# A change to a kernel

A Trainium2 kernel in Tile. Each change is traced through the code before it is run; then its result is given, and at the end why.

## The inputs

From the reference program:

~~~python
kernel_name = 'mk_conv_seq_d2_conv_nchw512_101b3e'
~~~

The reference program's inputs, by name, type and shape:

~~~text
x: float32 [8, 512, 32, 32]
L0_conv_gn_w: float32 [512]
L0_conv_gn_b: float32 [512]
L0_conv_qkv_w: float32 [1536, 512]
L0_conv_qkv_b: float32 [1536]
L0_conv_proj_w: float32 [512, 512]
L0_conv_proj_b: float32 [512]
L1_conv_wq: float32 [512, 512]
L1_conv_wk: float32 [512, 512]
L1_conv_wv: float32 [512, 512]
L1_conv_wo: float32 [512, 512]
L1_conv_ln_w: float32 [512]
L1_conv_ln_b: float32 [512]
~~~

## The kernel

This version passes the check below.

~~~python
from contextlib import ExitStack
import concourse.bass as bass
import concourse.tile as tile
from concourse import mybir
from concourse.bass import ts
from concourse.masks import make_identity, make_lower_triangular
from concourse._compat import with_exitstack
F32 = mybir.dt.float32
BF16 = mybir.dt.bfloat16
AF = mybir.ActivationFunctionType
ALU = mybir.AluOpType
AX = mybir.AxisListType
PSUM = bass.MemoryType.PSUM
DRAM = bass.MemoryType.DRAM
P = 128
B = 8
C = 512
N = 1024
CT = C // P
NB = N // P
NH = 2
HALF = N // NH
HEADS = 8
HD = 64
NPAIR = HEADS // 2
GROUP = 16
TOP = 256
RT = TOP // P
GN_EPS = 1e-5
LN_EPS = 1e-5
QK_SCALE = HD ** -0.5
SEL_SCALE = C ** -0.5
CLIP = 80.0
XT = 4
ET = mybir.EngineType
ORDERED = {ET.PE, ET.DVE, ET.Activation, ET.Pool}
F32_MAX = 3.4028234663852886e38
SLOT = """
take- sc0+ sc1+ spread inv- empty0 keep1+ fill1 keep0+ sub1 sub0 val6- exp1 sc2+ max1+
exp0 sc3+ sub3 div- empty1 sub7 sub4 fill2 keep2+ max3+ exp3 val0 max2+ val1 exp7 exp4
add1 add3 keep3+ add4 sub5 val3 sc4+ sc5+ empty2 fill3 exp5 val7 add7 empty3 sub2 keep5+
val5 max4+ val4 max5+ sub6 fill4 keep4+ empty4 add5 exp2 sc6+ max6+ exp6 sc7+ add2 keep6+
max7+ add6 keep7+ fill0+ turn+ den neg+ val2
"""
BATCH = """
vkeep6- square1 inv-- put4 put2 holder- add3--- keep1 square2 back4--- att0-- att1-- who-
row6 put1 row0 add4--- row7 keep0 back7--- square0 row3 keep6 attk0-- put0 square3 vo0 row5
vput7- square6 getx- vput4- attk1-- keep3 square7 square5 add7--- vput5- back6--- keep7
finite vo1 attput-- add6--- vput0- vkeep0 keep5 spread1 spread0 selt1- fetch1-- imp1 imp0
count2 fetch0-- put6 selt0- count5 vo3 count7 vkeep1 selk1- selk0- qk1- count6 count3 qk0-
fetch5-- qk2- vput6- vput3- stats0- stats1- vput2- qk3- root0- stats2- root2- fetch2-- norm0-
vkeep3 put5 norm2- vput1- root1- vo4 vkeep4 stats3- fetch3-- norm1- vo2 root3- back0--
fetch6-- fetch4-- norm3- fetch7-- normt1- normt0- count4 vkeep2 add0-- put3 put7 back5--
normt2- normt3- scale2- scale3- row4+ add5-- back1-- scale1- count0 back2-- vo5 scale0-
count1 square4+ keep4+ place score0- score1- clip- back3-- vo6 vkeep5 pick0 add1-- exp- vo7
getv- add2-- pick1 row2+ probt- vkeep7 row1+ probk- keep2+
"""
END = """
vput7-- put2- keep1- add3---- square1- att0--- put1- holder-- inv--- who-- row0- vkeep6--
back4---- square2- row6- attk0--- row3- back7---- add7---- att1--- square0- back6----
add4---- row7- keep0- put4- square6- row5- keep6- keep7- attk1--- vo1- vo0- vput0-- put0-
getx-- square3- square5- add6---- keep3- attput--- square7- fetch1--- keep5- finite- selt1--
spread0- spread1- vkeep1- imp1- vput5-- imp0- put6- selt0-- fetch6--- count5- fetch5---
selk0-- fetch3--- selk1-- vo3- qk0-- count7- vkeep0- count6- count3- qk1-- fetch0--- put5-
qk2-- stats1-- stats0-- root1-- fetch2--- vkeep3- back0--- root0-- vo4- qk3-- stats2--
count2- fetch4--- root2-- norm0-- vput0- norm1-- vkeep4- put3- add0--- stats3-- root3--
normt0-- vo2- vput2-- norm2-- vput4-- vput6-- normt1-- row4 scale1-- norm3-- normt2--
normt3-- vput1-- vkeep2- scale2-- scale0-- square4 keep4 fetch7--- scale3-- count1- vo5-
count0- score1-- back5--- score0-- put7- add5--- clip-- vput3-- vo6- count4- place- vo7-
vkeep5- exp-- pick0- vkeep7- back3--- row1 probt-- vkeep6- back1--- inv-- add1--- probk--
row2 keep1 square2 square1 back2--- getv-- put1 back4--- att0-- add3--- add2--- vput1- keep2
row7 pick1- row0 row3 row6 put4 holder- keep0 square7 square3 back7--- put2 keep7 attk0--
add4--- who- add7--- att1-- row5 getx- square5 vo0 keep3 square0 attk1-- attput-- fetch5--
fetch4-- square6 put0 vput5- vo1 back6--- fetch1-- finite keep6 selt1- selt0- keep5 spread0
vkeep0 spread1 imp0 imp1 selk0- add6--- selk1- vo3 vput7- vput3- count2 vkeep1 fetch2--
count5 fetch0-- fetch3-- fetch7-- put5 count3 qk0- stats0- qk1- root0- count7 qk2- stats1-
norm0- count6 root1- qk3- put3 vkeep3 stats2- stats3- vo2 vo4 put6 root2- root3- back0--
norm3- norm2- norm1- fetch6-- vkeep2 count0 add0-- normt2- back5-- vput4- vput6- vkeep4
normt1- normt3- scale2- vput4 normt0- add5-- scale3- scale1- vo5 scale0- score1- put7 vput2-
count1 count4 place back1-- pick1 score0- back2-- vo6 vkeep5 clip- add2-- pick0 vo7 holder
exp- probt- add1-- vput0 vkeep6 getv- vkeep7 probk- back3-- back4-- who back6-- att1- att0-
inv- back7-- attk0- attk1- vput2 getx add3-- selt0 add4-- attput- selk0 add7-- fetch0-
fetch7- selt1 selk1 vput6 fetch3- qk0 stats0 add6-- qk2 fetch1- qk1 root0 fetch2- stats2
root2 norm2 stats1 root1 qk3 fetch6- norm0 back0- stats3 vput7 norm1 normt1 root3 vput3 norm3
fetch4- vput1 normt2 fetch5- scale2 vput5 back1- normt3 scale3 normt0 scale1 scale0 add0-
add1- getv score0 score1 clip back4- back5- back3- exp back6- probt probk att0 inv att1 attk0
attk1 add4- attput add6- back7- fetch2 fetch3 fetch0 add5- fetch1 fetch4 back2 fetch6 add3-
add2 back2- back6 fetch7 back4 fetch5 add2- add6 add7- back0 back3 add0 add4 add3 back5 add5
back1 back7 add7 add1
"""
def in_order(text):
    steps = []
    for word in text.split():
        name = word.rstrip("+-")
        ahead = word.count("+") - word.count("-")
        kind = name.rstrip("0123456789")
        steps.append((kind, ahead, int(name[len(kind):] or 0)))
    return steps
@with_exitstack
def attention_then_topk_attention(
    ctx: ExitStack,
    tc: tile.TileContext,
    x: bass.AP,
    gn_w: bass.AP,
    gn_b: bass.AP,
    qkv_wT: bass.AP,
    qkv_b: bass.AP,
    v_b: bass.AP,
    proj_wT: bass.AP,
    proj_b: bass.AP,
    wqT: bass.AP,
    wkT: bass.AP,
    wvT: bass.AP,
    woT: bass.AP,
    ln_w: bass.AP,
    ln_b: bass.AP,
    out: bass.AP,
):
    nc = tc.nc
    const = ctx.enter_context(tc.tile_pool(name="const", bufs=1))
    dram = ctx.enter_context(tc.tile_pool(name="dram", bufs=1, space=DRAM))
    x1_dram = [dram.tile([P, CT, N], F32, tag=f"x1d{b}", name=f"x1d{b}") for b in range(B)]
    ident = const.tile([P, P], F32, tag="ident", name="ident")
    make_identity(nc, ident)
    def vector_of(src, cols, name):
        t = const.tile([P, cols], F32, tag=name, name=name)
        nc.scalar.dma_start(t, src)
        return t
    def rsqrt(pool, v, cols, eps, name):
        ve = pool.tile([P, cols], F32, tag="rs_ve", name=f"rs_ve_{name}")
        nc.vector.tensor_scalar_add(ve, v, eps)
        y = pool.tile([P, cols], F32, tag="rs_y", name=f"rs_y_{name}")
        nc.scalar.activation(y, ve, AF.Sqrt)
        nc.vector.reciprocal(y, y)
        t = pool.tile([P, cols], F32, tag="rs_t", name=f"rs_t_{name}")
        nc.vector.tensor_mul(t, y, y)
        nc.vector.tensor_mul(t, t, ve)
        nc.vector.tensor_scalar(t, t, -0.5, 1.5, ALU.mult, ALU.add)
        r = pool.tile([P, cols], F32, tag="rs_r", name=f"rs_r_{name}")
        nc.vector.tensor_mul(r, y, t)
        return r
    xp = ctx.enter_context(tc.tile_pool(name="xp", bufs=1))
    wide = ctx.enter_context(tc.tile_pool(name="wide", bufs=1))
    keep_pool = ctx.enter_context(tc.tile_pool(name="r1", bufs=2))
    x_dram = [dram.tile([N, C], F32, tag=f"sx{b}", name=f"sx{b}") for b in range(B)]
    v_dram = [dram.tile([N, C], F32, tag=f"sv{b}", name=f"sv{b}") for b in range(B)]
    a_dram = [dram.tile([TOP, C], F32, tag=f"sa{b}", name=f"sa{b}") for b in range(B)]
    lw = vector_of(ln_w, CT, "lw")
    lb = vector_of(ln_b, CT, "lb")
    before = const.tile([P, P], F32, tag="before", name="before")
    iota_f = const.tile([P, TOP], F32, tag="iota_f", name="iota_f")
    token = const.tile([P, NB, 2], BF16, tag="token", name="token")
    def constants():
        make_lower_triangular(nc, before, val=1.0, diag=False)
        nc.gpsimd.iota(
            iota_f, pattern=[[1, TOP]], base=0, channel_multiplier=0,
            allow_small_or_imprecise_dtypes=True,
        )
        part = const.tile([P, 2, NB], F32, tag="part", name="part")
        nc.gpsimd.iota(
            part[:, 0, :], pattern=[[0, NB]], base=0, channel_multiplier=1,
            allow_small_or_imprecise_dtypes=True,
        )
        nc.gpsimd.iota(
            part[:, 1, :], pattern=[[P, NB]], base=0, channel_multiplier=0,
            allow_small_or_imprecise_dtypes=True,
        )
        nc.vector.tensor_copy(token, part.rearrange("p k a -> p a k"))
    def load_x1(b):
        if b % 2:
            t = pools["x2"].tile([P, CT, N], F32, tag="x2", name=f"x1_{b}")
        else:
            t = xp.tile([P, CT, N], F32, tag="x1", name=f"x1_{b}")
        for c in range(CT):
            nc.sync.dma_start(t[:, c, :], x1_dram[b][:, c, :])
        x1[b] = t
    def load_layer1():
        t = wide.tile([P, CT, 3 * C], F32, tag="w3", name="w1")
        for i, (name, src) in enumerate((("q", wqT), ("k", wkT), ("vo", None))):
            w[name] = t[:, :, ts(i, C)]
        load_x1(0)
        for name, src in (("q", wqT), ("k", wkT)):
            nc.sync.dma_start(w[name], src.rearrange("(k p) o -> p k o", p=P))
    tiles, pools, x1, w = {}, {"r1": keep_pool}, {}, {}
    def bank(key):
        if key not in tiles:
            tiles[key] = pools["g"].tile(
                [P, C], F32, tag="g", name="b_" + "_".join(map(str, key))
            )
        return tiles[key]
    def get(pool, key, shape, tag, bufs, dtype=F32):
        if key not in tiles:
            name = "_".join(map(str, key))
            tiles[key] = pools[pool].tile(shape, dtype, tag=tag, name=name, bufs=bufs)
        return tiles[key]
    def row(b, j):
        pt = bank(("pt", b, j))
        for c in range(CT):
            nc.tensor.transpose(pt[:, ts(c, P)], x1[b][:, c, ts(j, P)], ident)
    def square(b, j):
        norm = get("r1", ("norm", b), [P, NB], "norm", 2)
        sq = keep_pool.tile([P, C], F32, tag="sq", name=f"sq_{b}_{j}", bufs=1)
        nc.scalar.activation(sq, tiles["pt", b, j], AF.Square, accum_out=norm[:, j : j + 1])
    def keep_row(b, j):
        nc.scalar.copy(get("r1", ("xT", b, j), [P, C], "xT", XT), tiles["pt", b, j])
    def put(b, j):
        nc.scalar.dma_start(x_dram[b][ts(j, P), :], tiles["xT", b, j])
    def finite(b, _):
        norm = tiles["norm", b]
        fin = keep_pool.tile([P, NB], F32, tag="fin", name=f"fin_{b}")
        nc.vector.tensor_scalar(fin, norm, 0.0, F32_MAX, ALU.max, ALU.min)
        col = get("r1", ("col", b), [P, NB], "col", 2)
        nc.vector.scalar_tensor_tensor(col, norm, F32_MAX, fin, ALU.is_le, ALU.mult)
    def spread_row(b, j):
        pi = bank(("pi", b, j))
        for i in range(NB // 2):
            nb = j * (NB // 2) + i
            nc.tensor.transpose(
                pi[:, ts(i, P)], tiles["col", b][:, nb : nb + 1].broadcast_to([P, P]), ident
            )
    def imp(b, j):
        t = get("rp", ("imp", b), [P, N], "imp", 1)
        nc.scalar.copy(t[:, ts(j, HALF)], tiles["pi", b, j])
    def count(b, j):
        cnt = get("r1", ("count", b), [P, 3, NB], "count", 2)
        imps = tiles["imp", b]
        mine = tiles["col", b][:, j : j + 1]
        lo, hi = j * P, (j + 1) * P
        junk = tiles.get("junk")
        if junk is None:
            junk = pools["rp"].tile([P, N], F32, tag="junk", name=f"junk_{b}_{j}", bufs=1)
        if lo:
            nc.vector.tensor_scalar(
                junk[:, :lo], imps[:, :lo], mine, None, ALU.is_ge, ALU.add,
                accum_out=cnt[:, 0, j : j + 1],
            )
        else:
            nc.vector.memset(cnt[:, 0, 0:1], 0.0)
        nc.vector.tensor_scalar(
            junk[:, lo:], imps[:, lo:], mine, None, ALU.is_gt, ALU.add,
            accum_out=cnt[:, 1, j : j + 1],
        )
        nc.vector.scalar_tensor_tensor(
            junk[:, lo:hi], imps[:, lo:hi], mine, before, ALU.is_equal, ALU.mult,
            accum_out=cnt[:, 2, j : j + 1],
        )
    def vo(b, j):
        pv = bank(("pv", b, j))
        for k in range(CT):
            nc.tensor.matmul(
                pv, x1[b][:, k, ts(j, P)], w["vo"][:, k, :],
                start=(k == 0), stop=(k == CT - 1),
            )
    def vkeep(b, j):
        if ("V", b) not in tiles:
            if b % 3:
                tiles["V", b] = pools["up"].tile([P, NB, C], F32, tag=f"V{b % 3}", name=f"V_{b}")
            else:
                tiles["V", b] = xp.tile([P, CT, N], F32, tag="x0", name=f"V_{b}").rearrange(
                    "p c (a n) -> p (c a) n", n=C
                )
        V = tiles["V", b]
        nc.scalar.copy(V[:, j, :], tiles["pv", b, j])
    def vput(b, j):
        nc.scalar.dma_start(v_dram[b][ts(j, P), :], tiles["V", b][:, j, :])
    def place(b, _):
        cnt = tiles["count", b]
        t = get("rp", ("place", b), [P, NB], "place", 2)
        nc.vector.tensor_add(t, cnt[:, 0, :], cnt[:, 1, :])
        nc.vector.tensor_add(t, t, cnt[:, 2, :])
        nc.vector.tensor_copy(get("rp", ("at", b), [P, NB], "at", 4, mybir.dt.uint32), t)
    def pick(b, j):
        for i in range(NB // 2):
            nb = j * (NB // 2) + i
            t = get("rp", ("pick", b, nb), [P, TOP], "pick", NB, BF16)
            nc.vector.tensor_scalar(
                t, iota_f, tiles["place", b][:, nb : nb + 1], None, ALU.is_equal
            )
    def holder(b, _):
        pn = bank(("pn", b))
        for rb in range(RT):
            for nb in range(NB):
                nc.tensor.matmul(
                    pn[:, ts(rb, 2)], tiles["pick", b, nb][:, ts(rb, P)], token[:, nb, :],
                    start=(nb == 0), stop=(nb == NB - 1),
                )
    def who(b, _):
        f = pools["rp"].tile([P, RT], F32, tag="who", name=f"who_{b}")
        pn = tiles["pn", b][:, : 2 * RT].rearrange("p (r k) -> p r k", k=2)
        nc.vector.tensor_reduce(f, pn, AX.X, ALU.add)
        nc.vector.tensor_copy(get("rp", ("who", b), [P, RT], "holder", 2, mybir.dt.uint32), f)
    def gather(name, pool, src):
        def step(b, _):
            t = get(pool, (name, b), [P, RT, C], name, 2)
            for rb in range(RT):
                nc.gpsimd.indirect_dma_start(
                    t[:, rb, :], None, src[b][:, :],
                    bass.IndirectOffsetOnAxis(
                        ap=tiles["who", b][:, rb : rb + 1], axis=0
                    ),
                    bounds_check=N - 1, oob_is_err=False,
                )
        return step
    def selt(b, j):
        pt = bank(("st", b, j)).rearrange("p (a n) -> p a n", n=TOP)
        for a in range(2):
            for rb in range(RT):
                nc.tensor.transpose(
                    pt[:, a, ts(rb, P)], tiles["sel", b][:, rb, ts(2 * j + a, P)], ident
                )
    def selk(b, j):
        t = get("mp", ("selT", b), [P, CT, TOP], "selT", 1)
        nc.scalar.copy(
            t[:, 2 * j : 2 * j + 2, :],
            tiles["st", b, j].rearrange("p (a n) -> p a n", n=TOP),
        )
    def qk(b, i):
        which, rb = divmod(i, RT)
        pp = bank(("pp", b, i))
        for k in range(CT):
            nc.tensor.matmul(
                pp, tiles["selT", b][:, k, ts(rb, P)], w["qk"[which]][:, k, :],
                start=(k == 0), stop=(k == CT - 1),
            )
    def stats(b, i):
        bs = pools["mp"].tile([P, 6], F32, tag="bs", name=f"lbs_{b}_{i}", bufs=4)
        nc.vector.bn_stats(bs, tiles["pp", b, i])
        mv = get("mp", ("mv", b, i), [P, 2], "mv", 6)
        nc.vector.bn_aggr(mv, bs)
        nc.vector.tensor_scalar_add(
            get("mp", ("ve", b, i), [P, 1], "ve", 6), mv[:, 1:2], LN_EPS
        )
    def root(b, i):
        nc.scalar.activation(
            get("mp", ("sd", b, i), [P, 1], "sd", 6), tiles["ve", b, i], AF.Sqrt
        )
    def normal(b, i):
        which, rb = divmod(i, RT)
        ve, y = tiles["ve", b, i], tiles["sd", b, i]
        nc.vector.reciprocal(y, y)
        t = pools["mp"].tile([P, 1], F32, tag="nt", name=f"nt_{b}_{i}", bufs=4)
        nc.vector.tensor_mul(t, y, y)
        nc.vector.tensor_mul(t, t, ve)
        nc.vector.tensor_scalar(t, t, -0.5, 1.5, ALU.mult, ALU.add)
        nc.vector.tensor_mul(t, t, y)
        rows_ = get("mp", ("rows", b, which), [P, RT, C], "rows", 2)
        nc.vector.tensor_scalar(
            rows_[:, rb, :], tiles["pp", b, i], tiles["mv", b, i][:, 0:1], t,
            ALU.subtract, ALU.mult,
        )
    def normt(b, i):
        which, c2 = divmod(i, CT // 2)
        pt = bank(("nt", b, i)).rearrange("p (a n) -> p a n", n=TOP)
        for a in range(2):
            for rb in range(RT):
                nc.tensor.transpose(
                    pt[:, a, ts(rb, P)],
                    tiles["rows", b, which][:, rb, ts(2 * c2 + a, P)], ident,
                )
    def scale(b, i):
        which, c2 = divmod(i, CT // 2)
        pt = tiles["nt", b, i].rearrange("p (a n) -> p a n", n=TOP)
        t = get("mp", ("t", b, which), [P, CT, TOP], "t" + "qk"[which], 1)
        for a in range(2):
            c = 2 * c2 + a
            if which == 0:
                nc.scalar.activation(
                    t[:, c, :], pt[:, a, :], AF.Identity,
                    bias=lb[:, c : c + 1], scale=lw[:, c : c + 1],
                )
            else:
                nc.vector.tensor_scalar(
                    t[:, c, :], pt[:, a, :], lw[:, c : c + 1], lb[:, c : c + 1],
                    ALU.mult, ALU.add,
                )
    def score(b, rb):
        if ("sc", b) not in tiles:
            bank(("sc", b))
        psc = tiles["sc", b].rearrange("p (a n) -> p a n", n=TOP)
        for k in range(CT):
            nc.tensor.matmul(
                psc[:, rb, :], tiles["t", b, 0][:, k, ts(rb, P)], tiles["t", b, 1][:, k, :],
                start=(k == 0), stop=(k == CT - 1),
            )
    def clip(b, _):
        psc = tiles["sc", b].rearrange("p (a n) -> p a n", n=TOP)
        fin = pools["mp"].tile([P, RT, TOP], F32, tag="sfin", name=f"sfin_{b}", bufs=1)
        nc.vector.tensor_scalar(fin, psc, 0.0, 0.0, ALU.mult, ALU.is_equal)
        s = get("mp", ("s", b), [P, RT, TOP], "s", 1)
        nc.vector.tensor_scalar(s, psc, SEL_SCALE, CLIP, ALU.mult, ALU.min)
        nc.vector.scalar_tensor_tensor(s, s, -CLIP, fin, ALU.max, ALU.mult)
        nc.vector.tensor_reduce(
            get("mp", ("nm", b), [P, RT], "nm", 2), s, AX.X, ALU.max, negate=True
        )
    def exp(b, _):
        s, den = tiles["s", b], get("mp", ("den", b), [P, RT], "den", 2)
        for rb in range(RT):
            nc.scalar.activation(
                s[:, rb, :], s[:, rb, :], AF.Exp, bias=tiles["nm", b][:, rb : rb + 1],
                accum_out=den[:, rb : rb + 1],
            )
    def inv(b, _):
        nc.vector.reciprocal(tiles["den", b], tiles["den", b])
    def probt(b, _):
        pt = bank(("ppt", b)).rearrange("p (a n) -> p a n", n=TOP)
        for jb in range(RT):
            for rb in range(RT):
                nc.tensor.transpose(
                    pt[:, jb, ts(rb, P)], tiles["s", b][:, rb, ts(jb, P)], ident
                )
    def probk(b, _):
        nc.scalar.copy(
            get("mp", ("sT", b), [P, RT, TOP], "sT", 1),
            tiles["ppt", b].rearrange("p (a n) -> p a n", n=TOP),
        )
    def att(b, rb):
        pa = bank(("pa", b, rb))
        for jb in range(RT):
            nc.tensor.matmul(
                pa, tiles["sT", b][:, jb, ts(rb, P)], tiles["vs", b][:, jb, :],
                start=(jb == 0), stop=(jb == RT - 1),
            )
    def attk(b, rb):
        t = get("mp", ("att", b), [P, RT, C], "att", 1)
        nc.vector.tensor_scalar_mul(
            t[:, rb, :], tiles["pa", b, rb], tiles["den", b][:, rb : rb + 1]
        )
    def attput(b, _):
        nc.sync.dma_start(
            a_dram[b].rearrange("(r p) c -> p r c", p=P), tiles["att", b]
        )
    def fetch(b, j):
        nc.gpsimd.indirect_dma_start(
            tiles["V", b][:, j, :], None, a_dram[b][:, :],
            bass.IndirectOffsetOnAxis(ap=tiles["at", b][:, j : j + 1], axis=0),
            bounds_check=TOP - 1, oob_is_err=False,
        )
    def residual(b, i):
        ct, hf = divmod(i, NH)
        t = get("op", ("y", b, i), [P, HALF], "y", 6)
        nc.sync.dma_start(t, x1_dram[b][:, ct, ts(hf, HALF)])
    def back(b, i):
        ct, hf = divmod(i, NH)
        po = bank(("po", b, i))
        for j in range(HALF // P):
            nc.tensor.transpose(
                po[:, ts(j, P)],
                tiles["V", b][:, hf * (HALF // P) + j, ts(ct, P)], ident,
            )
    def add(b, i):
        ct, hf = divmod(i, NH)
        y = tiles["y", b, i]
        nc.vector.tensor_add(y, tiles["po", b, i], y)
        nc.sync.dma_start(out[b, ts(ct, P), ts(hf, HALF)], y)
    STEPS1 = {
        "row": row, "square": square, "keep": keep_row, "put": put, "finite": finite,
        "spread": spread_row, "imp": imp, "count": count, "vo": vo, "vkeep": vkeep,
        "vput": vput, "place": place, "pick": pick, "holder": holder, "who": who,
        "getx": gather("sel", "mp", x_dram), "getv": gather("vs", "mp", v_dram),
        "selt": selt, "selk": selk, "qk": qk, "stats": stats, "root": root,
        "norm": normal, "normt": normt, "scale": scale, "score": score, "clip": clip,
        "exp": exp, "inv": inv, "probt": probt, "probk": probk, "att": att,
        "attk": attk, "attput": attput, "fetch": fetch, "back": back, "add": add,
    }
    EARLY = {"row", "square", "keep", "put", "finite", "spread", "imp", "count", "vo", "vkeep", "vput"}
    def layer1():
        with ExitStack() as st:
            for name, bufs in (("x2", 1), ("rp", 2), ("up", 1), ("mp", 2), ("op", 3)):
                pools[name] = st.enter_context(tc.tile_pool(name=f"{name}_1", bufs=bufs))
            pools["g"] = st.enter_context(tc.tile_pool(name="ps_g1", bufs=8, space=PSUM))
            order = in_order(BATCH)
            steps = []
            for t in range(-1, B - 2):
                if 0 <= t:
                    steps.append(("load", t + 1, 0))
                steps += [
                    (name, t + ahead, i) for name, ahead, i in order
                    if 0 <= t + ahead and (t + ahead or name not in EARLY)
                ]
            steps.append(("load", B - 1, 0))
            steps += [(name, B - 1 + ahead, i) for name, ahead, i in in_order(END)]
            loads = iter([(b, i) for name, b, i in steps if name == "add"])
            with tc.manual_schedule(engines=ORDERED):
                for _ in range(4):
                    residual(*next(loads))
                for name, b, i in steps:
                    if name == "load":
                        load_x1(b)
                        continue
                    STEPS1[name](b, i)
                    if name == "add":
                        for one in [next(loads, None)]:
                            if one:
                                residual(*one)
    def layer0():
        with ExitStack() as st:
            qp = st.enter_context(tc.tile_pool(name="qp", bufs=2))
            wpool = st.enter_context(tc.tile_pool(name="w0", bufs=1))
            vp = st.enter_context(tc.tile_pool(name="vp", bufs=2))
            op = st.enter_context(tc.tile_pool(name="op0", bufs=NPAIR + 2))
            ep = st.enter_context(tc.tile_pool(name="ep", bufs=14))
            mp = st.enter_context(tc.tile_pool(name="mp0", bufs=1))
            ap = st.enter_context(tc.tile_pool(name="ap", bufs=2))
            rp = st.enter_context(tc.tile_pool(name="rp0", bufs=2))
            sp = st.enter_context(tc.tile_pool(name="sp", bufs=2))
            ps_m = st.enter_context(tc.tile_pool(name="ps_m", bufs=1, space=PSUM))
            ps_s = st.enter_context(tc.tile_pool(name="ps_s", bufs=2, space=PSUM))
            ps_a = st.enter_context(tc.tile_pool(name="ps_a", bufs=1, space=PSUM))
            ps_g = st.enter_context(tc.tile_pool(name="ps_g", bufs=1, space=PSUM))
            def load_x(b):
                t = xp.tile([P, CT, N], F32, tag=f"x{b % 2}", name=f"x_{b}")
                for c in range(CT):
                    nc.sync.dma_start(t[:, c, :], x[b, ts(c, P), :])
                return t
            hs = {0: load_x(0)}
            gw = vector_of(gn_w, CT, "gw")
            gb = vector_of(gn_b, CT, "gb")
            wqkv = wide.tile([P, CT, 3 * C], F32, tag="w3", name="wqkv")
            wsrc = qkv_wT.rearrange("(k p) o -> p k o", p=P)
            for part in range(3):
                nc.sync.dma_start(wqkv[:, :, ts(part, C)], wsrc[:, :, ts(part, C)])
            bqkv = vector_of(qkv_b, 3 * CT, "bqkv")
            wp = wpool.tile([P, CT, C], F32, tag="wp", name="wp")
            nc.sync.dma_start(wp, proj_wT.rearrange("(k p) o -> p k o", p=P))
            bp = vector_of(proj_b, CT, "bp")
            gmat = wpool.tile([P, P], F32, tag="gmat", name="gmat")
            g3 = gmat.rearrange("p (g j) -> p g j", j=GROUP)
            nc.gpsimd.memset(gmat, 1.0 / GROUP)
            nc.gpsimd.affine_select(
                out=g3, in_=g3, compare_op=ALU.is_ge, fill=0.0, base=0,
                pattern=[[-GROUP, P // GROUP], [0, GROUP]], channel_multiplier=1,
            )
            nc.gpsimd.affine_select(
                out=g3, in_=g3, compare_op=ALU.is_ge, fill=0.0, base=GROUP - 1,
                pattern=[[GROUP, P // GROUP], [0, GROUP]], channel_multiplier=-1,
            )
            ones0 = wpool.tile([P, P], F32, tag="ones0", name="ones0")
            nc.gpsimd.memset(ones0, 1.0)
            vs, qs, ks, os = {}, {}, {}, {}
            raw, high, sums, avs, dens, gns, groups, resid = {}, {}, {}, {}, {}, {}, {}, {}
            def norm_stats(b, c):
                if c == 0:
                    gns[b] = sp.tile([P, CT, 2], F32, tag="mv", name=f"mv_{b}")
                bs = sp.tile([P, NH, 6], F32, tag="bs", name=f"bs_{b}_{c}")
                for hf in range(NH):
                    nc.vector.bn_stats(bs[:, hf, :], hs[b][:, c, ts(hf, HALF)])
                nc.vector.bn_aggr(gns[b][:, c, :], bs)
            def norm_mean(b):
                mv = gns[b]
                pm = ps_g.tile([P, HALF], F32, tag="g", name=f"pm_{b}")
                nc.tensor.matmul(pm[:, :CT], gmat, mv[:, :, 0], start=True, stop=True)
                gm = sp.tile([P, CT], F32, tag="gm", name=f"gm_{b}")
                nc.vector.tensor_copy(gm, pm[:, :CT])
                d = sp.tile([P, CT], F32, tag="gd", name=f"gd_{b}")
                nc.vector.tensor_sub(d, mv[:, :, 0], gm)
                nc.vector.tensor_mul(d, d, d)
                nc.vector.tensor_add(d, d, mv[:, :, 1])
                gns[b] = gm, d
            def norm_apply(b):
                xt = hs[b]
                gm, d = gns.pop(b)
                pv = ps_g.tile([P, HALF], F32, tag="g", name=f"pv_{b}")
                nc.tensor.matmul(pv[:, :CT], gmat, d, start=True, stop=True)
                rstd = rsqrt(sp, pv[:, :CT], CT, GN_EPS, f"gn{b}")
                sc = sp.tile([P, CT], F32, tag="gsc", name=f"gsc_{b}")
                nc.vector.tensor_mul(sc, rstd, gw)
                sh = sp.tile([P, CT], F32, tag="gsh", name=f"gsh_{b}")
                nc.vector.tensor_mul(sh, gm, sc)
                nc.vector.tensor_sub(sh, gb, sh)
                for c in range(CT):
                    nc.vector.tensor_scalar(
                        xt[:, c, :], xt[:, c, :], sc[:, c : c + 1], sh[:, c : c + 1],
                        ALU.mult, ALU.add,
                    )
            def project(p, which, hf):
                b, hp = divmod(p, NPAIR)
                all_ = (qs, ks)[which]
                ot = which * CT + hp
                def fill(pq):
                    for k in range(CT):
                        nc.tensor.matmul(
                            pq, wqkv[:, k, ts(ot, P)], hs[b][:, k, ts(hf, HALF)],
                            start=(k == 0), stop=(k == CT - 1),
                        )
                def empty(pq):
                    if hf == 0:
                        all_[p] = qp.tile([P, N], F32, tag="qk"[which], name=f"{'qk'[which]}_{p}")
                    nc.scalar.activation(
                        all_[p][:, ts(hf, HALF)], pq, AF.Identity, bias=bqkv[:, ot : ot + 1],
                    )
                return fill, empty
            def v_tokens(m, part):
                b, hm = divmod(m, NPAIR // 2)
                def fill(pv):
                    for j in range(2):
                        for k in range(CT):
                            nc.tensor.matmul(
                                pv[:, ts(j, 2 * P)], hs[b][:, k, ts(2 * part + j, P)],
                                wqkv[:, k, 2 * C + hm * 2 * P : 2 * C + (hm + 1) * 2 * P],
                                start=(k == 0), stop=(k == CT - 1),
                            )
                def empty(pv):
                    if part == 0:
                        vs[m] = vp.tile([P, NB, 2 * P], F32, tag="v", name=f"v_{m}")
                    nc.scalar.copy(
                        vs[m][:, ts(part, 2), :], pv.rearrange("p (a c) -> p a c", c=2 * P)
                    )
                return fill, empty
            def project_out(b, mt, hf):
                def fill(po):
                    for k in range(CT):
                        nc.tensor.matmul(
                            po, wp[:, k, ts(mt, P)], os[b * NPAIR + k][:, ts(hf, HALF)],
                            start=(k == 0), stop=(k == CT - 1),
                        )
                def empty(po):
                    xr = resid.pop((b, mt, hf))
                    nc.vector.scalar_tensor_tensor(
                        xr, po, pb[:, mt : mt + 1], xr, ALU.add, ALU.add,
                    )
                    nc.sync.dma_start(x1_dram[b][:, mt, ts(hf, HALF)], xr)
                return fill, empty
            def load_residual(b, mt, hf):
                xr = rp.tile([P, HALF], F32, tag="xr", name=f"xr_{b}_{mt}_{hf}")
                nc.sync.dma_start(xr, x[b, ts(mt, P), ts(hf, HALF)])
                resid[b, mt, hf] = xr
            pb = wpool.tile([P, CT], F32, tag="pb", name="pb")
            def bias_out(mt):
                def fill(pt):
                    for k in range(CT):
                        nc.tensor.matmul(
                            pt[:, :1], wp[:, k, ts(mt, P)],
                            bqkv[:, 2 * CT + k : 2 * CT + k + 1],
                            start=(k == 0), stop=(k == CT - 1),
                        )
                def empty(pt):
                    nc.vector.tensor_add(pb[:, mt : mt + 1], pt[:, :1], bp[:, mt : mt + 1])
                return fill, empty
            PAIRS = B * NPAIR
            UNITS = PAIRS * NH
            def side(t):
                todo = []
                p, hf = divmod(t, NH)
                b, at = divmod(t, NPAIR * NH)
                m, part = divmod(t, 2 * NH)
                if hf == 0 and p + 1 < PAIRS:
                    todo += [project(p + 1, 1, h) for h in range(NH)]
                if hf == 1 and p + 2 < PAIRS:
                    todo += [project(p + 2, 0, h) for h in range(NH)]
                if m + 1 < PAIRS // 2:
                    todo.append(v_tokens(m + 1, part))
                if 1 <= at <= CT:
                    if b:
                        todo += [project_out(b - 1, at - 1, h) for h in range(NH)]
                    else:
                        todo.append(bias_out(at - 1))
                if t == UNITS - 3:
                    todo += [turned_values(mt) for mt in range(CT)] + [joint(0)]
                if t == UNITS - 2:
                    todo += [joint(c) for c in range(1, CT)] + [token_rows(j) for j in range(2)]
                if t == UNITS - 1:
                    todo += [token_rows(j) for j in range(2, 7)]
                return todo
            def turned_values(mt):
                def fill(pt):
                    for c in range(CT):
                        nc.tensor.transpose(pt[:, ts(c, P)], pair[:, c, ts(mt, P)], ident)
                def empty(pt):
                    if mt == 0:
                        tiles["wvn"] = vp.tile([P, NB, 2 * P], F32, tag="v", name="wvn").rearrange(
                            "p (m a) c -> p m (a c)", m=CT
                        )
                    nc.scalar.copy(tiles["wvn"][:, mt, :], pt)
                pair = tiles["pair"]
                return fill, empty
            def joint(c):
                def fill(pt):
                    for mt in range(CT):
                        nc.tensor.matmul(
                            pt, tiles["wvn"][:, mt, ts(c, P)], tiles["pair"][:, mt, C:],
                            start=(mt == 0), stop=(mt == CT - 1),
                        )
                def empty(pt):
                    nc.scalar.copy(w["vo"][:, c, :], pt)
                return fill, empty
            def token_rows(j):
                def fill(pt):
                    tiles["pt", 0, j] = pt
                    row(0, j)
                def empty(pt):
                    square(0, j)
                    keep_row(0, j)
                    put(0, j)
                return fill, empty
            def token_values(j):
                def fill(pv):
                    tiles["pv", 0, j] = pv
                    vo(0, j)
                def empty(pv):
                    vkeep(0, j)
                    vput(0, j)
                return fill, empty
            sides, banks = {}, {}
            def fill(t, i):
                if t not in sides:
                    sides[t] = side(t)
                if i < len(sides[t]):
                    banks[t, i] = ps_g.tile([P, HALF], F32, tag="g", name=f"g_{t}_{i}")
                    sides[t][i][0](banks[t, i])
            def empty(t, i):
                if (t, i) in banks:
                    sides[t][i][1](banks.pop((t, i)))
            def scores(t, j):
                p, hf = divmod(t, NH)
                sc = ps_s.tile([P, 2, HALF], F32, tag="s", name=f"sc_{t}_{j}")
                for hh in range(2):
                    r = slice(HD * hh, HD * hh + HD)
                    nc.tensor.matmul(
                        sc[:, hh, :], ks[p][r, ts(j, P)], qs[p][r, ts(hf, HALF)],
                        start=True, stop=True,
                    )
                banks["s", t, j] = sc
                raw[t, j] = ep.tile([P, 2, HALF], F32, tag="e", name=f"e_{t}_{j}")
            def keep(t, j):
                nc.scalar.copy(raw[t, j], banks["s", t, j])
            def highest(t, j):
                if j == 1:
                    high[t] = mp.tile([P, 2, HALF], F32, tag="high", name=f"high_{t}")
                nc.vector.tensor_tensor(
                    high[t], banks["s", t, j], raw[t, 0] if j == 1 else high[t], ALU.max
                )
            def turn(t, _):
                m = high.pop(t).rearrange("p a n -> p (a n)")
                pt = ps_s.tile([P, 2 * HALF // P, P], F32, tag="s", name=f"pt_{t}")
                for i in range(2 * HALF // P):
                    nc.tensor.transpose(pt[:, i, :], m[:, ts(i, P)], ident)
                banks["t", t] = pt
            def negate(t, _):
                nm = sp.tile([P, 2 * HALF // P], F32, tag="nm", name=f"nm_{t}")
                nc.vector.tensor_reduce(nm, banks.pop(("t", t)), AX.X, ALU.max, negate=True)
                high[t] = nm
            def spread(t, _):
                nm = high.pop(t)
                ns = ps_m.tile([P, 2, HALF], F32, tag="m", name=f"ns_{t}")
                flat = ns.rearrange("p a n -> p (a n)")
                for i in range(2 * HALF // P):
                    nc.tensor.transpose(
                        flat[:, ts(i, P)], nm[:, i : i + 1].broadcast_to([P, P]), ident
                    )
                high[t] = ns
            def shift(t, j):
                nc.vector.tensor_tensor(raw[t, j], raw[t, j], high[t], ALU.add)
            def exponential(t, j):
                nc.scalar.activation(raw[t, j], raw[t, j], AF.Exp, scale=QK_SCALE)
            def add(t, j):
                if j == 1:
                    sums[t] = ap.tile([P, 2, HALF], F32, tag="es", name=f"es_{t}", bufs=1)
                nc.gpsimd.tensor_add(sums[t], raw[t, 0] if j == 1 else sums[t], raw[t, j])
            def values(t, j):
                p, hf = divmod(t, NH)
                if j == FIRST:
                    avs[t] = ps_a.tile([P, HALF], F32, tag="av", name=f"av_{t}")
                e = raw[t, j]
                for hh in range(2):
                    nc.tensor.matmul(
                        avs[t][HD * hh : HD * hh + HD, :],
                        vs[p // 2][:, j, (p % 2) * P + HD * hh : (p % 2) * P + HD * hh + HD],
                        e[:, hh, :], start=(j == FIRST), stop=(j == LAST),
                    )
            def total(t, _):
                den = ps_s.tile([P, 2, HALF], F32, tag="s", name=f"den_{t}")
                es = sums.pop(t)
                for hh in range(2):
                    nc.tensor.matmul(
                        den[HD * hh : HD * hh + HD, 0, :], ones0[:, :HD], es[:, hh, :],
                        start=True, stop=True,
                    )
                dens[t] = den
            def take(t, _):
                ri = ap.tile([P, HALF], F32, tag="ri", name=f"ri_{t}")
                nc.scalar.copy(ri, dens[t][:, 0, :])
                dens[t] = ri
            def invert(t, _):
                nc.vector.reciprocal(dens[t], dens[t])
            def divide(t, _):
                p, hf = divmod(t, NH)
                if hf == 0:
                    os[p] = op.tile([P, N], F32, tag="o", name=f"o_{p}")
                nc.vector.tensor_mul(os[p][:, ts(hf, HALF)], avs.pop(t), dens.pop(t))
            STEPS = {
                "sc": scores, "keep": keep, "max": highest, "turn": turn, "neg": negate,
                "spread": spread, "sub": shift, "exp": exponential, "add": add, "val": values,
                "den": total, "take": take, "inv": invert, "div": divide,
                "fill": fill, "empty": empty,
            }
            order = in_order(SLOT)
            by_age = sorted(
                (-ahead, i, j) for i, (name, ahead, j) in enumerate(order) if name == "val"
            )
            FIRST, LAST = by_age[0][2], by_age[-1][2]
            last = []
            def also(step):
                if len(last) % 3 == 2:
                    pt = ps_g.tile([P, HALF], F32, tag="g", name=f"last_{len(last)}")
                else:
                    pt = ps_s.tile([P, 2, HALF], F32, tag="s", name=f"last_{len(last)}")[:, 0, :]
                step[0](pt)
                last.append((step[1], pt))
                if len(last) > 1:
                    last[-2][0](last[-2][1])
            def importance(j):
                def fill(pi):
                    tiles["pi", 0, j] = pi
                    spread_row(0, j)
                return fill, lambda pi: imp(0, j)
            def spare(name):
                return ep.tile([P, 2, HALF], F32, tag="e", name=name).rearrange("p a n -> p (a n)")
            def count_first(j):
                tiles["junk"] = spare(f"junk_{j}")
                count(0, j)
                del tiles["junk"]
            def begin_layer1():
                also(token_rows(7))
                also(token_values(0))
                finite(0, 0)
                also(token_values(1))
                tiles["imp", 0] = spare("imp_0")
                also(importance(0))
                also(importance(1))
                also(token_values(2))
                count_first(0)
                count_first(1)
                total(UNITS - 1, 0)
            def finish():
                outs = [(mt, hf) for hf in range(NH) for mt in range(CT)]
                for i, one in enumerate(outs):
                    load_residual(B - 1, *one)
                    also(project_out(B - 1, *one))
                    if i < 5:
                        also(token_values(3 + i))
                    if i < 6:
                        count_first(2 + i)
                last[-1][0](last[-1][1])
            with tc.manual_schedule(engines=ORDERED):
                for c in range(CT):
                    norm_stats(0, c)
                norm_mean(0)
                norm_apply(0)
                first = [project(0, which, hf) for which in (1, 0) for hf in range(NH)]
                first += [v_tokens(0, part) for part in range(2 * NH)]
                first += [project(1, 0, hf) for hf in range(NH)]
                for i, (begin, end) in enumerate(first):
                    pt = ps_g.tile([P, HALF], F32, tag="g", name=f"first_{i}")
                    begin(pt)
                    end(pt)
                for t in range(-1, UNITS + 1):
                    b, at = divmod(t, NPAIR * NH)
                    norm = 0 <= t and b + 1 < B
                    if norm and at == 0:
                        hs[b + 1] = load_x(b + 1)
                    if b == B - 1 and at == 0:
                        pair = tiles["pair"] = xp.tile([P, CT, N], F32, tag="x0", name="pair")
                        for i, src in enumerate((wvT, woT)):
                            nc.sync.dma_start(
                                pair[:, :, ts(i, C)], src.rearrange("(k p) o -> p k o", p=P)
                            )
                    if t == 2:
                        constants()
                    if t == UNITS - 3:
                        load_layer1()
                    if 0 < b < B and 1 <= at <= CT:
                        for hf in range(NH):
                            load_residual(b - 1, at - 1, hf)
                    for name, ahead, j in order:
                        if 0 <= t + ahead < UNITS and (name, t) != ("den", UNITS - 1):
                            STEPS[name](t + ahead, j)
                        if norm and name == "div" and at < CT:
                            norm_stats(b + 1, at)
                        if norm and at == CT - 1 and (name, j) == ("empty", 1):
                            norm_mean(b + 1)
                        if norm and at == CT - 1 and (name, j) == ("empty", 3):
                            norm_apply(b + 1)
                    if t == UNITS - 1:
                        begin_layer1()
                finish()
    layer0()
    layer1()
def kernel(**inputs):
    import numpy as _np
    import concourse.bacc as _bacc
    import concourse.tile as _tile
    from concourse import mybir as _mybir
    from concourse.bass_utils import run_bass_kernel_spmd as _run
    def whole(a):
        return _np.ascontiguousarray(a)
    def columns(a):
        return whole(_np.reshape(a, (-1, P)).T)
    i = {name: _np.asarray(a) for name, a in inputs.items()}
    laid = {
        "x": whole(i["x"]).reshape(B, C, N),
        "gn_w": columns(i["L0_conv_gn_w"]),
        "gn_b": columns(i["L0_conv_gn_b"]),
        "qkv_wT": whole(i["L0_conv_qkv_w"].T),
        "qkv_b": columns(i["L0_conv_qkv_b"]),
        "v_b": whole(i["L0_conv_qkv_b"][2 * C :]).reshape(1, C),
        "proj_wT": whole(i["L0_conv_proj_w"].T),
        "proj_b": columns(i["L0_conv_proj_b"]),
        "wqT": whole(i["L1_conv_wq"].T),
        "wkT": whole(i["L1_conv_wk"].T),
        "wvT": whole(i["L1_conv_wv"].T),
        "woT": whole(i["L1_conv_wo"].T),
        "ln_w": columns(i["L1_conv_ln_w"]),
        "ln_b": columns(i["L1_conv_ln_b"]),
    }
    nc = _bacc.Bacc("TRN2", target_bir_lowering=False, num_devices=1)
    arrays, args = {}, []
    for name, a in laid.items():
        arrays[f"in_{name}_dram"] = a
        args.append(
            nc.dram_tensor(f"in_{name}_dram", a.shape, _mybir.dt.from_np(a.dtype), kind="ExternalInput").ap()
        )
    args.append(nc.dram_tensor("out_0_dram", (B, C, N), F32, kind="ExternalOutput").ap())
    with _tile.TileContext(nc) as tc:
        attention_then_topk_attention(tc, *args)
    r = _run(nc, [arrays], core_ids=[0])
    return r.results[0]["out_0_dram"].reshape(B, C, 32, 32)
~~~

## The check

Each version is built for the chip and then run in the instruction-level simulator with its race detector on. The run must end, and the outputs must be finite and agree with the reference within bounds. A version can fail by a data race, a semaphore race, a deadlock, NaN or inf, wrong values, a read of memory that it has not written, or a refusal by the build. The simulator fills memory that was never written with NaN and refuses most reads of bytes that still belong to an earlier tile. Tile gives a tile its slot at its first write; tiles of one tag take their slots in the order in which the code first writes them, while other ready work may be reordered; a deadlock over slots is found when the kernel is built. The race detector takes semaphore waits and drains, with what follows from them, as order. Queue order serves between TensorE's matmuls and transposes, except in the row-tile case below; on another engine it does not order a compute instruction's write after an earlier compute instruction's read, whatever the distance. It also counts as data races, when nothing orders them, two engines on one PSUM bank and 32-partition quadrant, reads included; two matmuls from different row tiles of one tiling mode into one bank and quadrant; and two Pool instructions in which different Q7 cores both read or both write the same 16 partitions, the cores being counted from each operand's start partition. A wait on an engine's compute instruction covers its earlier compute instructions. Most reads of SBUF or PSUM bytes last written under another tensor's name are refused, padding included.

## Change 1, to the kernel above

~~~diff
--- before.py
+++ after.py
@@ -654,13 +654,22 @@
                         todo += [project_out(b - 1, at - 1, h) for h in range(NH)]
                     else:
                         todo.append(bias_out(at - 1))
+                if t == UNITS - 4:
+                    held.extend([todo.pop(), todo.pop()])
                 if t == UNITS - 3:
-                    todo += [turned_values(mt) for mt in range(CT)] + [joint(0)]
+                    todo += [
+                        turned_values(0), held.pop(), turned_values(1), held.pop(),
+                        turned_values(2),
+                    ]
                 if t == UNITS - 2:
-                    todo += [joint(c) for c in range(1, CT)] + [token_rows(j) for j in range(2)]
+                    todo += [turned_values(3)] + [joint(c) for c in range(CT)]
                 if t == UNITS - 1:
-                    todo += [token_rows(j) for j in range(2, 7)]
+                    todo += [
+                        token_rows(0), token_values(0), project_out(B - 1, 0, 0),
+                        project_out(B - 1, 1, 0), token_rows(1),
+                    ]
                 return todo
+            held = []
             def turned_values(mt):
                 def fill(pt):
                     for c in range(CT):
@@ -820,26 +829,28 @@
                 count(0, j)
                 del tiles["junk"]
             def begin_layer1():
-                also(token_rows(7))
-                also(token_values(0))
+                for one in (
+                    token_rows(2), token_rows(3), token_values(1), token_rows(4), token_rows(5),
+                    token_values(2), token_rows(6), token_rows(7), token_values(3),
+                ):
+                    also(one)
                 finite(0, 0)
-                also(token_values(1))
                 tiles["imp", 0] = spare("imp_0")
                 also(importance(0))
                 also(importance(1))
-                also(token_values(2))
-                count_first(0)
-                count_first(1)
+                also(token_values(4))
+                for j in range(4):
+                    count_first(j)
                 total(UNITS - 1, 0)
             def finish():
-                outs = [(mt, hf) for hf in range(NH) for mt in range(CT)]
+                outs = [(mt, 0) for mt in (2, 3)] + [(mt, 1) for mt in range(CT)]
                 for i, one in enumerate(outs):
                     load_residual(B - 1, *one)
                     also(project_out(B - 1, *one))
-                    if i < 5:
-                        also(token_values(3 + i))
-                    if i < 6:
-                        count_first(2 + i)
+                    if i < 3:
+                        also(token_values(5 + i))
+                    if i < 4:
+                        count_first(4 + i)
                 last[-1][0](last[-1][1])
             with tc.manual_schedule(engines=ORDERED):
                 for c in range(CT):
@@ -871,6 +882,9 @@
                     if 0 < b < B and 1 <= at <= CT:
                         for hf in range(NH):
                             load_residual(b - 1, at - 1, hf)
+                    if t == UNITS - 1:
+                        for mt in range(2):
+                            load_residual(B - 1, mt, 0)
                     for name, ahead, j in order:
                         if 0 <= t + ahead < UNITS and (name, t) != ("den", UNITS - 1):
                             STEPS[name](t + ahead, j)
~~~

### Trace

1. The hunks, in order.
 - `side(t)`: at t = UNITS-4 two closures go into `held`. Unit UNITS-3 becomes `turned_values(0)`, held, `turned_values(1)`, held, `turned_values(2)`. Unit UNITS-2 becomes `turned_values(3)` and four `joint`. Unit UNITS-1 becomes token rows, one token value and two `project_out(B - 1, ...)`. Touched: `ps_g` tag "g" (one slot), `wvn`, `w["vo"]`, `os` tiles, `resid`.
 - `begin_layer1`: more rows and values, counts 0 to 3. Touched: tags "s", "g", "e", "xT", `V`, `junk`.
 - `finish`: six outputs instead of eight, values 5 to 7, counts 4 to 7.
 - Main loop: at t = UNITS-1, two residual loads into `rp` tag "xr" (two slots).

2. Numbers. PAIRS = 8*4 = 32 and UNITS = 64. Unit 60: p=30, hf=0, b=7, at=4, m=15. `project(31, 1, h)` gives two entries, `m + 1 < 16` is false, and `1 <= at <= CT` gives `project_out(6, 3, 0)` and `project_out(6, 3, 1)`. The list is four long. `held.extend([todo.pop(), todo.pop()])` stores [po(6,3,1), po(6,3,0)]. Unit 61 has at=5 and hf=1 with p+2=32, so nothing of its own. Its list is turned(0), po(6,3,0), turned(1), po(6,3,1), turned(2). `held = []` is assigned before any `side` call runs, so the closure finds it. The order of the pops is right, and each list is at most five, which matches fill0 to fill4.

3. Is `wvn` complete before `joint(0)`? turned(0..2) are emptied in trip 61. turned(3) is entry 0 of unit 62: filled by `fill0+` at the end of trip 61 and emptied by `empty0` in trip 62. SLOT has `empty0 keep1+ fill1`, so joint(0) at fill1 follows. `tiles["pair"]` exists from trip 56. `w["vo"]` is named by `load_layer1` in trip 61, before joint(0) is emptied in trip 62. This closes. The `wide` slot was last read by `project(31, 1, h)` in unit 60, also before `load_layer1`.

4. Does `project_out(7, 0, 0)` at unit 63, entry 2 read an `os[31]` half that has been written? `divide(62)` has hf=0, creates `os[31]` and writes columns 0 to 511. It runs as `div-` in trip 63. SLOT has `div- empty1 sub7 sub4 fill2`, so fill2 comes after. Key and bytes are both there. Its residuals are loaded at the start of trip 63 and popped at empty2 and empty3. The two slots of "xr" were last taken by (6,3,0) and (6,3,1), emptied in trip 61. This closes.

5. What does the delay of po(6,3,*) hold alive? Each fill reads `os[b * NPAIR + k]`, which with b=6 is os[24], os[25], os[26], os[27]. These were read in unit 60 before (entries 2 and 3, both in trip 60). Now po(6,3,0) is filled at fill1 of trip 61 and po(6,3,1) at fill3 of trip 61.
 The pool is `op` with `bufs=NPAIR + 2` = 6, and tag "o" is used only in `divide`:
 `if hf == 0: os[p] = op.tile([P, N], F32, tag="o", ...)`.
 By trip 60 the tiles held are os[24], os[25], os[26], os[27] (po(6,3) still to come), plus os[28] and os[29] (units 56 to 59, still needed by po(7,*)). That is six of six.

6. When is the seventh first written? `div-` in trip 61 is `divide(60)`: p=30, hf=0, hence os[30]. Its write is `nc.vector.tensor_mul(os[p][:, ts(hf, HALF)], avs.pop(t), dens.pop(t))` on DVE. It needs one of os[24..27] free, thus the last reader po(6,3,1), on PE at fill3 of trip 61.
 Position in SLOT: `... fill1 ... sub3 div- empty1 sub7 sub4 fill2 ... val0 ... val1 ... empty2 fill3`. fill1 comes before `div-`, but fill3 comes well after. In the earlier version both closures were filled in trip 60, so os[24] was free before divide(60).

7. Could the scheduler move fill3 ahead of `div-`? PE and DVE are both in `ORDERED`, and the loop is inside `tc.manual_schedule(engines=ORDERED)`, so each keeps its code order. The PE could still run past the DVE if nothing on its way to fill3 waited for DVE. At least two things do:
 - fill2 (turned(1)) takes the only slot of `ps_g`. That slot holds po(6,3,0) until `empty1`, whose `nc.vector.scalar_tensor_tensor(xr, po, ...)` stands behind `div-` on DVE.
 - `val0` in trip 61 is before fill3. `by_age` has six as the aged entry (key 1), so FIRST is 0, and `values(61, 0)` takes the only slot of `ps_a`. That slot is held by avs[60] until `divide(60)` reads it.
 So divide(60) waits for fill3's matmuls. These follow fill2 and val0 on PE, and both need DVE to have passed divide(60). The cycle is closed by either path.

8. Does an earlier free slot exist? os[24..27] are all operands of the same accumulation at k=0..3, for po(6,3,1) at columns 512 to 1023, so none is released separately before it. os[28] and os[29] are read by `project_out(7, ...)` from trip 63 on. Earlier images check the count: with b=5, po(5,3,1) is filled in trip 52 and os[26] is first written in trip 53, so six slots just suffice. The change uses up exactly that trip of slack.

9. Remaining places, briefly. `vkeep(0, 0)` already runs in trip 63 and takes "x0" from `pair`, whose last reader joint(3) is in trip 62. Token rows 0 to 7 each appear once: 0 and 1 in unit 63, 2 to 7 in `begin_layer1`. `finite` follows, and emptying lags one step: `finite(0, 0)` comes after `also(token_values(3))`, at which point token_rows(7) is emptied, so all norms exist. Values are 0, 1, 2, 3, 4, then 5 to 7. Counts 0 to 3 follow `also(token_values(4))`, which empties importance(1). Outputs (0,0) and (1,0) are in unit 63 and the other six are in `finish`. None of these adds a fault.

10. Weighing. The data flow of the rearranged work is complete and ordered. The one fault found is the delay of po(6,3,1) past the first write of os[30], with six "o" slots all live. It depends on code order and fixed buffer counts alone, so it holds on every schedule, and a slot cycle is found while the kernel is built, before any value is computed. The forecast is a deadlock over the "o" slots in trip 61.

Verdict before the run: it deadlocks (chance of passing: 3 in 100).

### Result

The version deadlocked.

~~~text
DeadlockException: Deadlock detected!
Tile xr_7_0_0_10071 (needed by I-10072, InstDMACopy from kernel.py::625) is waiting for a slot of tag 'xr' of pool 'rp0' (bufs=2); all of that tag's slots are held by xr_6_3_0_9634, xr_6_3_1_9636.
Tile x1_2_10480 (needed by I-10481, InstDMACopy from kernel.py::175) is waiting for a slot of tag 'x1' of pool 'xp' (bufs=1); all of that tag's slots are held by x1_0_9768.
Tile o_30_9821 (needed by I-9822, InstTensorTensor from kernel.py::798) is waiting for a slot of tag 'o' of pool 'op0' (bufs=6); all of that tag's slots are held by o_24_7976, o_25_8299, o_26_8645, o_27_8924, o_28_9211, o_29_9526.
Tile g_61_2_9827 (needed by I-9828, InstMatmult from kernel.py::676) is waiting for a slot of tag 'g' of pool 'ps_g' (bufs=1); all of that tag's slots are held by g_61_1_9798.
If the tiles on a line above must be live at the same time, raise bufs= for their tag or give some of them another tag.
  line 937, in kernel: with _tile.TileContext(nc) as tc:
~~~

## Trying a fix

Steps 5 to 7 found this fault: `o_30` waits while `o_24` to `o_29` fill the six slots, and `g_61_2` waits behind `g_61_1`. Both held fills must precede `div-` of trip 61, so they need entries 0 and 1 of that unit.

~~~diff
--- before.py
+++ after.py
@@ -659,5 +659,5 @@
                 if t == UNITS - 3:
                     todo += [
-                        turned_values(0), held.pop(), turned_values(1), held.pop(),
+                        held.pop(), held.pop(), turned_values(0), turned_values(1),
                         turned_values(2),
                     ]
~~~

`fill0+` of trip 60 and `fill1` of trip 61 now finish the reads of `os[24]` to `os[27]` before `div-` writes `os[30]`; `empty0`, which frees the bank for `fill1`, also precedes it. `turned_values(0)` still creates `wvn` before the other copies, and all four precede `joint(0)`. No buffer is added. The rearranged tail has not run before, so a fault hidden there is the remaining risk, a small one. Chance of passing: 90 in 100.

The patched version passed the check.

The run confirms that the deadlock is gone and the rearranged tail passes the check; no hunk was tested alone, and the patched version was not run on a chip. The patch cures the fault for the check, with no added buffer. It gives up the alternation of held outputs with `turned_values`, and one held fill returns to trip 60. Keeping `project_out(6, 3, 0)` in unit 60 and only the other at entry 0 is another place to mend.

## Why change 1 failed

A tile gets its slot at its first write, and tiles of one tag are first written in code order: both rules come from the check's statement. `manual_schedule(engines=ORDERED)` keeps PE and DVE in code order as well, so a reader placed later cannot free a slot for a write that it waits behind. The kernel was protected before the change because both outputs were filled in trip 60, one trip before `os[30]`, the seventh tile counted from `os[24]`, was first written.

On a chip. The build stops while the instructions are being ordered, so no program exists and nothing reaches a chip.

The trace in hindsight. The forecast was right, and steps 5 to 7 decided it. The second path of step 7, through `val0` and the single `ps_a` slot, agrees with the code, but PE stops earlier, at `fill2`, so the message does not show it. The recount of step 8 holds. The failed build left the closures of steps 3, 4 and 9 untested. The patched version then passed with the `joint`, token and tail parts as the change wrote them, which bears those closures out for the check; only the order of `turned_values` in step 3 differs.

To carry over. When deferred work on one in-order engine is moved to a later trip, find, in each tag whose tiles it reads, the next first write that must take one of their slots, and check whether the moved reader can be reached without that write and without anything ordered behind it.
